# Vector-engine tail reordered: scaling of the down-projection results interleaved with the activation quantisation

A Trainium2 kernel in raw Bass, reviewed for correctness before it was run.

## The reference

~~~python
import numpy as np
import jax
import jax.numpy as jnp
def _softmax(x, axis=-1):
    return jax.nn.softmax(x, axis=axis)
def _gelu(x):
    return jax.nn.gelu(x, approximate=True)
def _silu(x):
    return jax.nn.silu(x)
def _sigmoid(x):
    return jax.nn.sigmoid(x)
def _layernorm(x, axis=-1, eps=1e-05):
    m = jnp.mean(x, axis=axis, keepdims=True)
    v = jnp.var(x, axis=axis, keepdims=True)
    return (x - m) / jnp.sqrt(v + eps)
def _scatter_add(tgt, idx, src, axis=0):
    return tgt.at[idx].add(src)
def _segment_sum(src, seg, n):
    return jax.ops.segment_sum(src, seg, n)
kernel_name = 'mk_vit_tower_d1_tok_img1024_r4_b172aa'
def setup_inputs(seed: int=0):
    np.random.seed(seed)
    _w = jnp.asarray
    def _rec_inputs():
        import jax
        import jax.numpy as jnp
        _rk = jax.random.key(seed)
        x = -0.000392918 + 0.999932 * jax.random.normal(jax.random.fold_in(_rk, 1), (8, 256, 256, 1), jnp.float32)
        return x
    x = _rec_inputs()
    def _L0_tok_setup():
        import jax, jax.numpy as jnp
        import numpy as np
        INV_SQRT2 = 0.7071067811865476
        LEVEL = 3
        def _split(x, axis):
            ax = axis % x.ndim
            sl0 = [slice(None)] * x.ndim
            sl0[ax] = slice(0, None, 2)
            sl1 = [slice(None)] * x.ndim
            sl1[ax] = slice(1, None, 2)
            x0, x1 = (x[tuple(sl0)], x[tuple(sl1)])
            return ((x0 + x1) * INV_SQRT2, (x0 - x1) * INV_SQRT2)
        def _merge(lo, hi, axis):
            ax = axis % lo.ndim
            e = (lo + hi) * INV_SQRT2
            o = (lo - hi) * INV_SQRT2
            s = jnp.stack([e, o], axis=ax + 1)
            shape = list(lo.shape)
            shape[ax] *= 2
            return s.reshape(shape)
        def _dwt2(x):
            lo, hi = _split(x, -1)
            a, h = _split(lo, -2)
            v, d = _split(hi, -2)
            return (a, h, v, d)
        def _idwt2(a, h, v, d):
            lo = _merge(a, h, -2)
            hi = _merge(v, d, -2)
            return _merge(lo, hi, -1)
        key = jax.random.key(seed)
        ks = jax.random.split(key, 8)
        B, H, W = (16, 256, 256)
        x = jax.random.normal(ks[0], (B, H, W, 1), dtype=jnp.float32)
        na = H // 8 * (W // 8)
        n2 = H // 4 * (W // 4)
        n1 = H // 2 * (W // 2)
        scale = 0.02
        Wa = jax.random.normal(ks[1], (na, 1), dtype=jnp.float32) * scale
        ba = jnp.zeros((1,), jnp.float32)
        Wd1 = jax.random.normal(ks[2], (3 * na, 3), dtype=jnp.float32) * scale
        bd1 = jnp.zeros((3,), jnp.float32)
        Wd2 = jax.random.normal(ks[3], (3 * n2, 3), dtype=jnp.float32) * scale
        bd2 = jnp.zeros((3,), jnp.float32)
        Wd3 = jax.random.normal(ks[4], (3 * n1, 3), dtype=jnp.float32) * scale
        bd3 = jnp.zeros((3,), jnp.float32)
        return {'x': x, 'Wa': Wa, 'ba': ba, 'Wd1': Wd1, 'bd1': bd1, 'Wd2': Wd2, 'bd2': bd2, 'Wd3': Wd3, 'bd3': bd3}
    _L0_tok_all = _L0_tok_setup()
    _L0_tok_in = {k: v for k, v in _L0_tok_all.items() if k in ('Wa', 'ba', 'Wd1', 'bd1', 'Wd2', 'bd2', 'Wd3', 'bd3')}
    del _L0_tok_all
    def _L0_attn_setup():
        import jax, jax.numpy as jnp
        import numpy as np
        D_MODEL = 256
        D_HIDDEN = 64
        key = jax.random.key(seed)
        ks = jax.random.split(key, 10)
        B, T = (4, 1024)
        s = lambda fan_in: 1.0 / np.sqrt(fan_in)
        return {'x': jax.random.normal(ks[0], (B, T, D_MODEL), dtype=jnp.float32), 'A': jnp.log(jnp.arange(1, D_HIDDEN + 1, dtype=jnp.float32)), 'Wb': jax.random.uniform(ks[1], (D_MODEL, D_HIDDEN), jnp.float32, -s(D_MODEL), s(D_MODEL)), 'bb': jax.random.uniform(ks[2], (D_HIDDEN,), jnp.float32, -s(D_MODEL), s(D_MODEL)), 'Wc': jax.random.uniform(ks[3], (D_HIDDEN, D_MODEL), jnp.float32, -s(D_HIDDEN), s(D_HIDDEN)), 'bc': jax.random.uniform(ks[4], (D_MODEL,), jnp.float32, -s(D_HIDDEN), s(D_HIDDEN)), 'Wd': jax.random.uniform(ks[5], (D_MODEL, D_MODEL), jnp.float32, -s(D_MODEL), s(D_MODEL)), 'bd': jax.random.uniform(ks[6], (D_MODEL,), jnp.float32, -s(D_MODEL), s(D_MODEL)), 'Wdelta': jax.random.uniform(ks[7], (D_MODEL, D_HIDDEN), jnp.float32, -s(D_MODEL), s(D_MODEL)), 'bdelta': jax.random.uniform(ks[8], (D_HIDDEN,), jnp.float32, -s(D_MODEL), s(D_MODEL))}
    _L0_attn_all = _L0_attn_setup()
    _L0_attn_in = {k: v for k, v in _L0_attn_all.items() if k in ('A', 'Wb', 'bb', 'Wc', 'bc', 'Wd', 'bd', 'Wdelta', 'bdelta')}
    del _L0_attn_all
    def _L0_ffn_setup():
        import jax, jax.numpy as jnp
        import numpy as np
        QMAX = 127.0
        def _ste_round(v):
            return v + jax.lax.stop_gradient(jnp.round(v) - v)
        def _act_fake_quant(x, clip_factor):
            scale = jax.nn.sigmoid(clip_factor) * jnp.max(jnp.abs(x)) / QMAX
            return jnp.clip(_ste_round(x / scale), -QMAX - 1.0, QMAX) * scale
        def _weight_fake_quant(w):
            scale = jnp.max(jnp.abs(w), axis=1, keepdims=True) / QMAX
            return jnp.clip(_ste_round(w / scale), -QMAX - 1.0, QMAX) * scale
        key = jax.random.key(seed)
        k1, k2, k3, k4 = jax.random.split(key, 4)
        B, S, H, I = (8, 2048, 256, 704)
        return {'x': jax.random.normal(k1, (B, S, H), dtype=jnp.float32), 'clip_x': jnp.full((1,), 4.0, dtype=jnp.float32), 'clip_down': jnp.full((1,), 4.0, dtype=jnp.float32), 'w_gate': jax.random.normal(k2, (I, H), dtype=jnp.float32) * 0.02, 'w_up': jax.random.normal(k3, (I, H), dtype=jnp.float32) * 0.02, 'w_down': jax.random.normal(k4, (H, I), dtype=jnp.float32) * 0.02}
    _L0_ffn_all = _L0_ffn_setup()
    _L0_ffn_in = {k: v for k, v in _L0_ffn_all.items() if k in ('clip_x', 'clip_down', 'w_gate', 'w_up', 'w_down')}
    del _L0_ffn_all
    return {'x': x, 'L0_tok_Wa': _L0_tok_in['Wa'], 'L0_tok_ba': _L0_tok_in['ba'], 'L0_tok_Wd1': _L0_tok_in['Wd1'], 'L0_tok_bd1': _L0_tok_in['bd1'], 'L0_tok_Wd2': _L0_tok_in['Wd2'], 'L0_tok_bd2': _L0_tok_in['bd2'], 'L0_tok_Wd3': _L0_tok_in['Wd3'], 'L0_tok_bd3': _L0_tok_in['bd3'], 'L0_attn_A': _L0_attn_in['A'], 'L0_attn_Wb': _L0_attn_in['Wb'], 'L0_attn_bb': _L0_attn_in['bb'], 'L0_attn_Wc': _L0_attn_in['Wc'], 'L0_attn_bc': _L0_attn_in['bc'], 'L0_attn_Wd': _L0_attn_in['Wd'], 'L0_attn_bd': _L0_attn_in['bd'], 'L0_attn_Wdelta': _L0_attn_in['Wdelta'], 'L0_attn_bdelta': _L0_attn_in['bdelta'], 'L0_ffn_clip_x': _L0_ffn_in['clip_x'], 'L0_ffn_clip_down': _L0_ffn_in['clip_down'], 'L0_ffn_w_gate': _L0_ffn_in['w_gate'], 'L0_ffn_w_up': _L0_ffn_in['w_up'], 'L0_ffn_w_down': _L0_ffn_in['w_down']}
def reference(x, L0_tok_Wa, L0_tok_ba, L0_tok_Wd1, L0_tok_bd1, L0_tok_Wd2, L0_tok_bd2, L0_tok_Wd3, L0_tok_bd3, L0_attn_A, L0_attn_Wb, L0_attn_bb, L0_attn_Wc, L0_attn_bc, L0_attn_Wd, L0_attn_bd, L0_attn_Wdelta, L0_attn_bdelta, L0_ffn_clip_x, L0_ffn_clip_down, L0_ffn_w_gate, L0_ffn_w_up, L0_ffn_w_down):
    import jax
    import jax.numpy as jnp
    def _L0_tok_ref(x, Wa, ba, Wd1, bd1, Wd2, bd2, Wd3, bd3):
        import jax, jax.numpy as jnp
        import numpy as np
        INV_SQRT2 = 0.7071067811865476
        LEVEL = 3
        def _split(x, axis):
            ax = axis % x.ndim
            sl0 = [slice(None)] * x.ndim
            sl0[ax] = slice(0, None, 2)
            sl1 = [slice(None)] * x.ndim
            sl1[ax] = slice(1, None, 2)
            x0, x1 = (x[tuple(sl0)], x[tuple(sl1)])
            return ((x0 + x1) * INV_SQRT2, (x0 - x1) * INV_SQRT2)
        def _merge(lo, hi, axis):
            ax = axis % lo.ndim
            e = (lo + hi) * INV_SQRT2
            o = (lo - hi) * INV_SQRT2
            s = jnp.stack([e, o], axis=ax + 1)
            shape = list(lo.shape)
            shape[ax] *= 2
            return s.reshape(shape)
        def _dwt2(x):
            lo, hi = _split(x, -1)
            a, h = _split(lo, -2)
            v, d = _split(hi, -2)
            return (a, h, v, d)
        def _idwt2(a, h, v, d):
            lo = _merge(a, h, -2)
            hi = _merge(v, d, -2)
            return _merge(lo, hi, -1)
        img = x[..., 0]
        B = img.shape[0]
        details = []
        cur = img
        for _ in range(LEVEL):
            cur, h, v, d = _dwt2(cur)
            details.append((h, v, d))
        aw = jax.nn.sigmoid(cur.reshape(B, -1) @ Wa + ba)
        rec = cur * aw[:, :, None]
        det_params = [(Wd1, bd1), (Wd2, bd2), (Wd3, bd3)]
        for (h, v, d), (Wd, bd) in zip(reversed(details), det_params):
            flat = jnp.stack([h, v, d], axis=1).reshape(B, -1)
            w = jax.nn.softmax(flat @ Wd + bd, axis=-1)
            rec = _idwt2(rec, h * w[:, 0, None, None], v * w[:, 1, None, None], d * w[:, 2, None, None])
        return rec
    def _L0_attn_ref(x, A, Wb, bb, Wc, bc, Wd, bd, Wdelta, bdelta):
        import jax, jax.numpy as jnp
        import numpy as np
        D_MODEL = 256
        D_HIDDEN = 64
        delta = jax.nn.softplus(jnp.einsum('btc,ch->bth', x, Wdelta) + bdelta)
        A_log = -jax.nn.softplus(A)
        A_bar_log = delta * A_log
        B_bar = delta * (jnp.einsum('btc,ch->bth', x, Wb) + bb)
        A_log_cum = jnp.clip(jnp.cumsum(A_bar_log, axis=1), -20.0, 20.0)
        A_log_cum_shifted = jnp.concatenate([jnp.zeros_like(A_log_cum[:, :1, :]), A_log_cum[:, :-1, :]], axis=1)
        B_shift = B_bar * jnp.exp(-A_log_cum_shifted)
        h = jnp.exp(A_log_cum) * jnp.cumsum(B_shift, axis=1)
        out = jnp.einsum('bth,hc->btc', h, Wc) + bc + jnp.einsum('btc,cd->btd', x, Wd) + bd
        return out
    def _L0_ffn_ref(x, clip_x, clip_down, w_gate, w_up, w_down):
        import jax, jax.numpy as jnp
        import numpy as np
        QMAX = 127.0
        def _ste_round(v):
            return v + jax.lax.stop_gradient(jnp.round(v) - v)
        def _act_fake_quant(x, clip_factor):
            scale = jax.nn.sigmoid(clip_factor) * jnp.max(jnp.abs(x)) / QMAX
            return jnp.clip(_ste_round(x / scale), -QMAX - 1.0, QMAX) * scale
        def _weight_fake_quant(w):
            scale = jnp.max(jnp.abs(w), axis=1, keepdims=True) / QMAX
            return jnp.clip(_ste_round(w / scale), -QMAX - 1.0, QMAX) * scale
        xq = _act_fake_quant(x, clip_x[0])
        gate = jnp.einsum('bsh,ih->bsi', xq, _weight_fake_quant(w_gate))
        up = jnp.einsum('bsh,ih->bsi', xq, _weight_fake_quant(w_up))
        h = _act_fake_quant(jax.nn.silu(gate) * up, clip_down[0])
        return jnp.einsum('bsi,hi->bsh', h, _weight_fake_quant(w_down))
    h = _L0_tok_ref(x, L0_tok_Wa, L0_tok_ba, L0_tok_Wd1, L0_tok_bd1, L0_tok_Wd2, L0_tok_bd2, L0_tok_Wd3, L0_tok_bd3)
    h = h + _L0_attn_ref(_layernorm(h, axis=-1), L0_attn_A, L0_attn_Wb, L0_attn_bb, L0_attn_Wc, L0_attn_bc, L0_attn_Wd, L0_attn_bd, L0_attn_Wdelta, L0_attn_bdelta)
    h = h + _L0_ffn_ref(_layernorm(h, axis=-1), L0_ffn_clip_x, L0_ffn_clip_down, L0_ffn_w_gate, L0_ffn_w_up, L0_ffn_w_down)
    return h
_drawn_inputs = setup_inputs
def setup_inputs(seed=0):
    import zlib
    import numpy as np
    out = dict(_drawn_inputs(seed))
    spreads = {'L0_tok_bd1': (0.0, 0.8), 'L0_tok_bd2': (0.0, 0.8), 'L0_tok_bd3': (0.0, 0.8)}
    factors = {'L0_attn_bc': 3.079,
     'L0_attn_bd': 5.923,
     'L0_ffn_w_gate': 8.0,
     'L0_ffn_w_up': 7.888,
     'L0_ffn_w_down': 8.0}
    for name, (base, spread) in spreads.items():
        noise = np.random.default_rng([zlib.crc32(name.encode()), seed]).standard_normal(out[name].shape)
        drawn = base * np.exp(spread * noise) if base else spread * noise
        out[name] = jnp.asarray(drawn.astype(out[name].dtype))
    for name, factor in factors.items():
        out[name] = (out[name] * factor).astype(out[name].dtype)
    return out
~~~

## The kernel before

This version passed the check below.

Parts that the change does not touch are left out, as marked.

~~~python
from contextlib import ExitStack
import concourse.bass as bass
from concourse import mybir
def build_tower(nc, x, dot_weights, mixer_weights, channel_params, row_params, gate_rows, up_rows, down_rows, out):
    fp32, bf16, i16 = mybir.dt.float32, mybir.dt.bfloat16, mybir.dt.int16
    ALU, ACT, AX = mybir.AluOpType, mybir.ActivationFunctionType, mybir.AxisListType
    ABSMAX = bass.bass_isa.ReduceOp.absmax
    P = 128
    IMAGES, T, C, _ = x.shape
    HALVES = 2
    B = IMAGES // HALVES
    S = P // B
    R = T // S
    CH = C // P
    HID = P // 2
    INTER = down_rows.shape[2] - HID
    NT = INTER // P
    REST = INTER - NT * P
    TILES = NT + 1
    BLK = 512
    NBLK = HALVES * P * R // BLK
    TPB = BLK // P
    PAIR = B // 2 * T
    QMAX = 127.0
    EPS = 1e-5
    NW = 10
    A_, V_, H_, D_ = range(4)
    REF_ORDER = (H_, V_, D_)
    with ExitStack() as ctx:
        def sb(name, shape, dt=fp32):
            return ctx.enter_context(nc.sbuf_tensor(name, shape, dt))
        def sem(name):
            return ctx.enter_context(nc.semaphore(name))
# ... lines 34 to 137 left out
        dn_row = sb("dn_row", [P, C])
        out_row = sb("out_row", [P, C])
        sig = sb("sig", [P, 3, 2])
        xmax = sb("xmax", [P, 3])
# ... lines 142 to 148 left out
        xq = state_mem.take([P, HALVES, R, C], bf16, 2)
        xqT = state_mem.take([P, NBLK, CH, BLK], bf16, 2)
        NU = NBLK * NT + NBLK // 2
        SIL, UPS = 5, 2
        silu = state_mem.take([P, SIL, BLK])
        early.clear()
        act = early.take([P, NU, BLK])
        amax = sb("amax", [P, NU // 2])
        amaxg = sb("amaxg", [P, NU // 2])
        amax1 = sb("amax1", [P, 1])
        ascale = sb("ascale", [P, 1])
        ainv = sb("ainv", [P, 1])
        raw.clear()
        act_i = raw.take([P, NU, BLK], i16, 2)
        up_s = raw.take([P, UPS, BLK])
        middle.clear()
        act_q = middle.take([P, NU, BLK], bf16, 2)
        WARM = (14, 20, 31, 6)
        NPAIR = HALVES * R // 2
        state_mem.clear()
        scaled = state_mem.take([P, 4, 2 * C])
        early.clear()
        res = early.take([P, NPAIR, 2 * C])
        bank = [ctx.enter_context(nc.psum_tensor(f"bank{n}", [P, 512], fp32)) for n in range(8)]
        OWN = [4, 0]
        def own(half, k):
            return bank[OWN[half] + k]
        def xq_bank(k, c):
            n = 6 + c if k == 0 else 6 + (k + 1) % 2
            at = 0 if k == 0 else c * BLK
            return bank[n][:, :].bitcast(bf16)[:, at:at + BLK]
        def down_bank(n, i):
            return bank[0 if (n, i) == (NPAIR - 1, 1) else n]
        x_in = [sem(f"x_in{n}") for n in range(3)]
        wT_in = sem("wT_in")
# ... lines 184 to 209 left out
        xqT_dve_ready, up_out, pool_act_ready = sem("xqT_dve_ready"), sem("up_out"), sem("pool_act_ready")
        acti_ready, actq_ready = sem("acti_ready"), sem("actq_ready")
        down_done, scaled_ready, res_ready = sem("down_done"), sem("scaled_ready"), sem("res_ready")
        dve_res_ready, stored = sem("dve_res_ready"), sem("stored")
        class Steps:
            def __init__(self, engine, semaphore):
                self.engine, self.semaphore, self.n = engine, semaphore, 0
            def mark(self, instruction):
                self.n += 1
                instruction.then_inc(self.semaphore, 1)
                return self.n
            def wait(self, n):
                self.engine.wait_ge(self.semaphore, n)
            def link(self, instruction):
                self.wait(self.mark(instruction))
        units = []
        for k in range(NBLK):
            units += [(t, k, None) for t in range(NT)]
            if k % 2:
                units.append((NT, k - 1, k))
        unit_of = {}
        for u, (t, k0, k1) in enumerate(units):
            unit_of[t, k0] = u
            if k1 is not None:
                unit_of[t, k1] = u
        UNITS_BY_BLOCK = [sum(1 for _, k0, k1 in units if max(k0, k1 or 0) <= k) for k in range(NBLK)]
        QUANT_ORDER, BLOCK_DONE = [], {}
        for k in range(NBLK):
            if k % 2 == 0:
                QUANT_ORDER.append(unit_of[NT, k])
            QUANT_ORDER += [unit_of[t, k] for t in range(NT)]
            BLOCK_DONE[k] = len(QUANT_ORDER)
        ROUND_ON_DVE = QUANT_ORDER[0:6:2] + QUANT_ORDER[6::3]
        POOL_PAIRS = (0, 1, 2, 3, 4)
        POOL_UNITS = (1, 3, 5, 7, 9, 11, 13, 15, 17, 19)
# ... lines 245 to 250 left out
        def _(sp_eng):
# ... lines 252 to 263 left out
            on_dve = 0
            for n in range(NPAIR):
                for cut in ((slice(0, 2 * C),) if n < NPAIR - 1 else (slice(0, C), slice(C, 2 * C))):
                    if n in POOL_PAIRS:
                        sp_eng.wait_ge(res_ready, POOL_PAIRS.index(n) + 1)
                    else:
                        on_dve += 1
                        sp_eng.wait_ge(dve_res_ready, on_dve)
                    sp_eng.dma_start(ov[n // (R // 2)][n % (R // 2)][:, cut], res[:, n, cut]).then_inc(stored, 16)
            sp_eng.wait_ge(stored, 16 * (NPAIR + 1))
        @block.gpsimd
        def _(pool):
            seq = Steps(pool, pool_seq)
            seq.mark(nc.gpsimd.memset(ident[:, :], 0.0))
            seq.link(nc.gpsimd.memset(ones[:, :], 1.0))
            nc.gpsimd.affine_select(out=ident[:, :], in_=ident[:, :], compare_op=ALU.not_equal, fill=1.0, base=0,
# ... lines 280 to 285 left out
            seq.link(nc.gpsimd.memset(strip_mask[:, :, :], 0.0))
            for level, (lo, hi) in enumerate(((0, 3), (3, 6), (6, NW))):
                for b in range(B):
                    step = seq.mark(nc.gpsimd.affine_select(
                        out=strip_mask[:, lo:hi, :], in_=strip_mask[:, lo:hi, :], compare_op=ALU.not_equal,
                        fill=0.5 ** (level + 1), base=-S * b, pattern=[[0, hi - lo], [-1, S]], channel_multiplier=1))
                    seq.wait(step)
            seq.mark(nc.gpsimd.memset(minus_half[:, :], -0.5))
            for k, scale in enumerate((0.25, 0.0625, 0.015625, 0.015625)):
                seq.mark(nc.gpsimd.memset(level_scale[:, k:k + 1], scale))
            seq.mark(nc.gpsimd.memset(ones3[:, :], 1.0))
            seq.link(nc.gpsimd.memset(restart[:, :], 1.0))
            seq.link(nc.gpsimd.memset(restart[:, 0:PAIR:T], 0.0))
# ... lines 299 to 312 left out
            for k in range(3):
                seq.link(nc.gpsimd.tensor_scalar(bsel[:, k, :], bpart[:, k, :], row_of3[:, k:k + 1], None, ALU.mult))
            seq.link(nc.gpsimd.tensor_tensor(bsel[:, 0, :], bsel[:, 0, :], bsel[:, 1, :], ALU.add))
            nc.gpsimd.tensor_tensor(bias3[:, :], bsel[:, 0, :], bsel[:, 2, :], ALU.add).then_inc(bias3_ready, 1)
# ... lines 317 to 324 left out
            nc.gpsimd.partition_all_reduce(gmax[:, :], xmax[:, :], P, ABSMAX).then_inc(gmax_ready, 1)
            for m, u in enumerate(POOL_UNITS):
                pool.wait_ge(silu_ready, u + 1)
                pool.wait_ge(up_out, m + 1)
                nc.gpsimd.tensor_tensor(act[:, u, :], up_s[:, m % UPS, :], silu[:, u % SIL, :],
                                        ALU.mult).then_inc(pool_act_ready, 1)
            pool.wait_ge(amax_ready, NU // 2)
            nc.gpsimd.partition_all_reduce(amaxg[:, :], amax[:, :], P, ABSMAX).then_inc(amaxg_ready, 1)
# ... lines 333 to 339 left out
        def _(pe):
# ... lines 341 to 345 left out
            def bands_transposed(half):
                pieces = [band[0][:, half, b, r * P:(r + 1) * P] for b in REF_ORDER for r in range(4)]
                pieces += [band[1][:, half, b, :] for b in REF_ORDER]
                pieces += [band[2][:, half, :, :].rearrange("p b n -> p (b n)")]
                for n, piece in enumerate(pieces):
                    if n == 0:
                        pe.wait_ge(bands[half], 1)
# ... lines 353 to 381 left out
            def ffn_weights_transposed():
                for n in range(36):
# ... lines 384 to 390 left out
                    if kind < 2:
                        src = (wg_q, wu_q)[kind][:, t, c * P:(c + 1) * P]
                    else:
                        src = wdn_q[:, c, t * P:(t + 1) * P]
                    dst = own(0, n // 8 % 4)[:, :].bitcast(bf16)[:, (n % 8) * P:(n % 8 + 1) * P]
# ... lines 396 to 404 left out
            def xn_transposed(half, g):
                for c in range(CH):
                    for i in range(4):
                        r = 4 * g + i
                        if half == 1 and r >= R - 2:
                            pe.wait_ge(xn_late_ready, r - R + 3)
                        else:
                            pe.wait_ge(xn_ready, half * R + r + 1)
                        last = transpose(own(half, 2 * g + c)[:, i * P:(i + 1) * P],
                                         xn[:, half, r, c * P:(c + 1) * P], ident[:, :])
                    last.then_inc(xnT_psum, 1)
            def projections(half):
                if half == 0:
                    pe.wait_ge(mixer_in, 16)
                pe.wait_ge(xnT_ready, 4 * half + 4)
                for k, w in enumerate((wdel_t, wb_t)):
                    for pair in range(2):
                        for c in range(CH):
# ... lines 423 to 426 left out
            MIX = [2, 3, 0, 1]
# ... lines 428 to 451 left out
            def xq_transposed(k):
# ... lines 453 to 459 left out
                for c in range(CH):
                    dst = xq_bank(k, c)
                    for i in range(TPB):
                        half, r = divmod(k * TPB + i, R)
                        last = transpose(dst[:, i * P:(i + 1) * P],
                                         xq[:, half, r, c * P:(c + 1) * P], ident16[:, :])
                    if c == CH - 1 or k == 0:
                        last.then_inc(xqT_psum, 1)
            def gate_up(u):
# ... lines 469 to 474 left out
                for kind, done in ((0, gate_done), (1, up_done)):
                    if u >= 3:
                        if kind == 0:
                            pe.wait_ge(silu_ready, u - 2)
                        elif u - 3 in POOL_UNITS:
                            pe.wait_ge(up_out, pool_units(u - 2))
                        else:
                            pe.wait_ge(act_ready, dve_units(u - 2))
                    dst = bank[2 * (u % 3) + kind]
                    for n, k in enumerate((k0,) if k1 is None else (k0, k1)):
                        for c in range(CH):
                            w = wqT[:, 12 * kind + 2 * t + c, :]
                            if k1 is None:
                                last = nc.tensor.matmul(dst[:, :], w, xqT[:, k, c, :], start=(c == 0), stop=(c == CH - 1))
                            else:
                                last = nc.tensor.matmul(dst[n * REST:(n + 1) * REST, :], w[:, 0:REST],
                                                        xqT[:, k, c, :], start=(c == 0), stop=(c == CH - 1))
                    last.then_inc(done, 1)
            wdT = wqT[:, 24:36, :].rearrange("p (t c) n -> p t (c n)", c=CH)
            def down_tile(n, i, t, start, stop):
                k = 2 * n // TPB
                q = (2 * n + i) % TPB
                rows = slice(0, P) if t < NT else slice((k % 2) * REST, (k % 2 + 1) * REST)
                return nc.tensor.matmul(down_bank(n, i)[:, i * C:(i + 1) * C],
                                        act_q[rows, unit_of[t, k], q * P:(q + 1) * P], wdT[rows, t, :],
                                        start=start, stop=stop, skip_group_check=True)
            def down_first_block():
                for m, t in enumerate((NT, *range(NT))):
                    pe.wait_ge(actq_ready, m + 1)
                    for n in range(TPB // 2):
                        for i in range(2):
                            last = down_tile(n, i, t, start=(m == 0 and i == 0), stop=(m == NT))
                        if m == NT:
                            last.then_inc(down_done, 1)
            def down(n):
                pe.wait_ge(actq_ready, BLOCK_DONE[2 * n // TPB])
                for i in range(2):
                    if (n, i) == (NPAIR - 1, 1):
                        pe.wait_ge(scaled_ready, 1)
                    for t in range(TILES):
                        last = down_tile(n, i, t, start=(t == 0), stop=(t == NT))
                    if i == 1 or n == NPAIR - 1:
                        last.then_inc(down_done, 1)
            pe.wait_ge(ident_ready, 1)
            pe.wait_ge(x_in[0], 16)
# ... lines 520 to 545 left out
            xq_transposed(0)
            for k in range(NBLK):
                first = UNITS_BY_BLOCK[k - 1] if k else 0
                for u in range(first, UNITS_BY_BLOCK[k]):
                    if u == first + 2 and k + 1 < NBLK:
                        xq_transposed(k + 1)
                    gate_up(u)
            keep_warm(WARM[2], bank[7])
            down_first_block()
            for n in range(TPB // 2, NPAIR):
                down(n)
        @block.scalar
        def _(sc):
            seq = Steps(sc, act_seq)
            def coefficients():
                sc.wait_ge(col_in, 16)
                seq.mark(nc.scalar.activation(acol[:, 3:4], cols[:, 0:1], ACT.Relu))
                seq.link(nc.scalar.activation(acol[:, 0:1], cols[:, 0:1], ACT.Abs))
                seq.link(nc.scalar.activation(acol[:, 1:2], acol[:, 0:1], ACT.Exp, scale=-1.0))
# ... lines 565 to 579 left out
            def quantise_weights(kind):
                if kind == 0:
                    sc.wait_ge(winv_ready, 1)
                if kind < 2:
                    for t in range(TILES):
                        last = nc.scalar.activation((wg_i, wu_i)[kind][:, t, :], (wg_f, wu_f)[kind][:, t, :], ACT.Copy,
                                                    scale=winv[:, kind, t:t + 1])
                else:
                    for c in range(CH):
                        last = nc.scalar.activation(wdn_i[:, c, :], wdn_f[:, c, :], ACT.Copy, scale=winv[:, 2, c:c + 1])
                last.then_inc(wi_ready, 1)
            def ffn_weights_out(groups):
# ... lines 592 to 596 left out
                if 4 in groups:
                    sc.wait_ge(dn_psum, 1)
                    nc.scalar.activation(dn_row[:, :], own(0, 1)[:, 0:C], ACT.Copy).then_inc(wqT_ready, 1)
            def normalise(norm, half, rows):
                sc.wait_ge(nmr_ready, norm * HALVES + half + 1)
# ... lines 602 to 613 left out
            def softplus(half):
                sc.wait_ge(proj_done, 2 * half + 1)
                step = seq.mark(nc.scalar.activation(za[:, half, :], own(half, 0)[:, :], ACT.Abs, bias=cols[:, 2:3]))
                nc.scalar.activation(relu[:, half, :], own(half, 0)[:, :], ACT.Relu, bias=cols[:, 2:3]).then_inc(relu_ready, 1)
                seq.wait(step)
                seq.link(nc.scalar.activation(za[:, half, :], za[:, half, :], ACT.Exp, scale=-1.0))
                nc.scalar.activation(sp[:, half, :], za[:, half, :], ACT.Ln, bias=1.0).then_inc(sp_ready, 1)
# ... lines 621 to 662 left out
            sc.wait_ge(xinv_ready, 1)
            nc.scalar.activation(xq_i[:, 0, TPB:R, :], xn[:, 0, TPB:R, :], ACT.Copy, scale=xinv[:, :]).then_inc(xqi_ready, 1)
            sc.wait_ge(xqT_psum, 1)
            nc.scalar.activation(xqT[:, 0, 0, :], xq_bank(0, 0), ACT.Copy).then_inc(xqT_ready, 1)
            sc.wait_ge(gscale_ready, 1)
            for u, (t, k0, k1) in enumerate(units):
                if u - 2 in UNITS_BY_BLOCK[0:2]:
                    xq_out(2 + UNITS_BY_BLOCK.index(u - 2))
                sc.wait_ge(gate_done, u + 1)
                if u >= SIL:
                    if u - SIL in POOL_UNITS:
                        sc.wait_ge(pool_act_ready, pool_units(u - SIL + 1))
                    else:
                        sc.wait_ge(act_ready, dve_units(u - SIL + 1))
                nc.scalar.activation(silu[:, u % SIL, :], bank[2 * (u % 3)][:, :], ACT.Silu,
# ... lines 678 to 685 left out
            sc.wait_ge(ainv_ready, 1)
            for u in QUANT_ORDER:
                if u not in ROUND_ON_DVE:
                    nc.scalar.activation(act_i[:, u, :], act[:, u, :], ACT.Copy, scale=ainv[:, :]).then_inc(acti_ready, 1)
        @block.vector
        def _(dve):
            seq = Steps(dve, dve_seq)
            tt, ts, stt = nc.vector.tensor_tensor, nc.vector.tensor_scalar, nc.vector.scalar_tensor_tensor
            def analyse_level(n, half):
                rows, width = R >> n, C >> (n + 1)
                lh = lohi[n]
                if n == 0:
                    src = xt[:, half, :, :]
                    for q in range(2 if half == 0 else 1):
                        dve.wait_ge(x_in[q if half == 0 else 2], 16)
                        rr = slice(q * R // 2, (q + 1) * R // 2) if half == 0 else slice(0, R)
                        tt(lh[:, 0, rr, :], src[:, rr, 0::2], src[:, rr, 1::2], ALU.add)
                        step = seq.mark(tt(lh[:, 1, rr, :], src[:, rr, 0::2], src[:, rr, 1::2], ALU.subtract))
                else:
                    src = band[n - 1][:, half, A_, :].rearrange("p (r c) -> p r c", r=rows)
                    tt(lh[:, 0, :, :], src[:, :, 0::2], src[:, :, 1::2], ALU.add)
                    step = seq.mark(tt(lh[:, 1, :, :], src[:, :, 0::2], src[:, :, 1::2], ALU.subtract))
                seq.wait(step)
                dst = band[n][:, half, :, :].rearrange("p b (r c) -> p b r c", c=width)
                for op, lo in ((ALU.subtract, H_), (ALU.add, A_)):
# ... lines 711 to 714 left out
            def own_strips(half):
# ... lines 716 to 719 left out
                seq.link(tt(picked[:, half, :, :].rearrange("p j s -> p (j s)"), own(half, 0)[:, 0:NW * S],
                            strip_mask[:, :, :].rearrange("p j s -> p (j s)"), ALU.mult))
                nc.vector.tensor_reduce(part[:, half, :], picked[:, half, :, :], AX.X, ALU.add).then_inc(part_ready, 1)
            def shifted_logits(half):
                dve.wait_ge(logits_done, half + 1)
                lz = own(half, 0)[:, NW * S:NW * S + NW]
                l9 = lz[:, 0:9].rearrange("p (l j) -> p l j", j=3)
                seq.mark(ts(zc[:, half, 9:10], lz[:, 9:10], -1.0, None, ALU.mult))
                seq.link(nc.vector.tensor_reduce(top[:, half, :], l9, AX.X, ALU.max))
                tt(zc[:, half, 0:9].rearrange("p (l j) -> p l j", j=3), l9,
                   top[:, half, :].unsqueeze(2).to_broadcast([P, 3, 3]), ALU.subtract).then_inc(z_ready, 1)
            def band_weights(half):
                dve.wait_ge(ez_ready, half + 1)
                e9 = ez[:, half, 0:9].rearrange("p (l j) -> p l j", j=3)
                seq.mark(ts(den[:, half, 3:4], ez[:, half, 9:10], 1.0, None, ALU.add))
                seq.link(nc.vector.tensor_reduce(den[:, half, 0:3], e9, AX.X, ALU.add))
                seq.link(nc.vector.reciprocal(rden[:, half, :], den[:, half, :]))
                seq.link(tt(rscl[:, half, :], rden[:, half, :], level_scale[:, :], ALU.mult))
                tt(wts[:, half, :].rearrange("p (l j) -> p l j", j=3), e9,
                   rscl[:, half, 0:3].unsqueeze(2).to_broadcast([P, 3, 3]), ALU.mult).then_inc(wts_ready, 1)
                dve.wait_ge(wts_ready, half + 1)
                seq.mark(ts(avg3[:, half, :], band[2][:, half, A_, :], rscl[:, half, 3:4], None, ALU.mult))
                seq.link(ts(wneg[:, half, :], wts[:, half, :], -1.0, None, ALU.mult))
            def synthesise_level(n, half):
                width = C >> (n + 1)
                bandv = band[n][:, half, :, :].rearrange("p b (r c) -> p b r c", c=width)
                avg = rec[n + 1] if n < 2 else avg3[:, half, :].unsqueeze(1)
                dst = syn[n]
                vert = vband[n][:, half, :].rearrange("p (r c) -> p r c", c=width)
                for odd, w in enumerate((wts, wneg)):
                    stt(dst[:, 0, odd::2, :], bandv[:, H_, :, :], w[:, half, 3 * n:3 * n + 1], avg, ALU.mult, ALU.add)
                dve.wait_ge(v_ready, 3 * half + 3 - n)
                for odd, w in enumerate((wts, wneg)):
                    step = seq.mark(stt(dst[:, 1, odd::2, :], bandv[:, D_, :, :], w[:, half, 3 * n + 2:3 * n + 3], vert,
                                        ALU.mult, ALU.add))
                seq.wait(step)
                full = rec[n] if n else h[:, half, :, :]
                tt(full[:, :, 0::2], dst[:, 0, :, :], dst[:, 1, :, :], ALU.add)
                seq.link(tt(full[:, :, 1::2], dst[:, 0, :, :], dst[:, 1, :, :], ALU.subtract))
            def moments(norm, half, n):
                return seq.mark(nc.vector.bn_stats(stats[:, norm, half, 2 * n:2 * n + 2, :].rearrange("p r k -> p (r k)"),
                                                   h[:, half, 2 * n:2 * n + 2, :].rearrange("p r c -> p c r")))
            def variances(norm, half, step):
                seq.wait(step)
                ts(var[:, norm, half, :], stats[:, norm, half, :, 2], 1.0 / C, EPS, ALU.mult, ALU.add).then_inc(var_ready, 1)
            def centre(norm, half):
                dve.wait_ge(rstd_ready, norm * HALVES + half + 1)
                stt(nmr[:, norm, half, :], stats[:, norm, half, :, 1], -1.0, rstd[:, norm, half, :],
                    ALU.mult, ALU.mult).then_inc(nmr_ready, 1)
            def normalise_rows(norm, rows):
                dve.wait_ge(nmr_ready, norm * HALVES + 2)
                for r in rows:
                    ts(xn[:, 1, r, :], h[:, 1, r, :], rstd[:, norm, 1, r:r + 1], nmr[:, norm, 1, r:r + 1], ALU.mult,
                       ALU.add).then_inc(xn_late_ready, 1)
            def small_coefficients():
                dve.wait_ge(acol_a, 1)
                seq.link(tt(acol[:, 4:5], acol[:, 2:3], acol[:, 3:4], ALU.add))
                ts(acol[:, 4:5], acol[:, 4:5], -1.0, None, ALU.mult).then_inc(acol_ready, 1)
                dve.wait_ge(clip_e, 1)
                seq.link(ts(sig[:, 1, :], sig[:, 0, :], 1.0, None, ALU.add))
                seq.link(nc.vector.reciprocal(sig[:, 2, :], sig[:, 1, :]))
                seq.link(ts(sig[:, 2, :], sig[:, 2, :], 1.0 / QMAX, None, ALU.mult))
            def weight_maxima(kind):
                if kind < 2:
                    dve.wait_ge((gate_in, up_in)[kind], 16)
                    src = (wg_f, wu_f)[kind][:, :, :]
                    dst = wabs[:, kind, :]
                else:
                    dve.wait_ge(down_in, 16)
                    src, dst = wdn_f[:, :, 0:INTER], wabs[:, 2, 0:CH]
                return seq.mark(nc.vector.tensor_reduce(dst, src, AX.X, ALU.max, apply_absolute_value=True))
            def weight_scales(step):
                seq.wait(step)
                for kind, n in ((0, TILES), (1, TILES), (2, CH)):
                    step = seq.mark(ts(wscale[:, kind, 0:n], wabs[:, kind, 0:n], 1.0 / QMAX, None, ALU.mult))
                seq.wait(step)
                for kind, n in ((0, TILES), (1, TILES), (2, CH)):
                    last = nc.vector.reciprocal(winv[:, kind, 0:n], wscale[:, kind, 0:n])
                last.then_inc(winv_ready, 1)
                for c in range(CH):
                    last = ts(diag[:, c, :], ident[:, :], wscale[:, 2, c:c + 1], None, ALU.mult)
                last.then_inc(diag_ready, 1)
            def clamp_weights(kind):
                dve.wait_ge(wi_ready, kind + 1)
                src, dst = ((wg_i, wg_q), (wu_i, wu_q), (wdn_i, wdn_q))[kind]
                ts(dst[:, :, :], src[:, :, :], QMAX, -QMAX - 1.0, ALU.min, ALU.max).then_inc(wq_ready, 1)
            def state_inputs(half):
                dve.wait_ge(sp_ready, half + 1)
# ... lines 808 to 811 left out
                stt(bbar[:, half, :], own(half, 1)[:, :], cols[:, 1:2], delta[:, :],
                    ALU.add, ALU.mult).then_inc(bbar_ready, 1)
                dve.wait_ge(rate_ready, half + 1)
                seq.link(nc.vector.tensor_tensor_scan(csum[:, :], restart[:, :], rate[:, :], 0.0,
                                                      ALU.mult, ALU.add))
                ts(alog[:, half, :], csum[:, :], -20.0, 20.0, ALU.max, ALU.min).then_inc(alog_ready, 1)
            def state(half):
                dve.wait_ge(edn_ready, half + 1)
                dve.wait_ge(bbar_ready, half + 1)
                seq.link(tt(bsh[:, :], bbar[:, half, :], edn[:, half, :], ALU.mult))
                seq.link(nc.vector.tensor_tensor_scan(hs[:, :], restart[:, :], bsh[:, :], 0.0,
                                                      ALU.mult, ALU.add))
                dve.wait_ge(eup_ready, half + 1)
                tt(hT[:, half, :], eup[:, half, :], hs[:, :], ALU.mult).then_inc(hT_ready, 1)
            def add_mix(half, pairs):
                for n in pairs:
# ... lines 828 to 889 left out
            seq.link(tt(gmax1[:, :], gmax[:, 0:1], gmax[:, 1:2], ALU.max))
            seq.link(stt(xscale[:, :], gmax1[:, :], gmax[:, 2:3], sig[:, 2, 0:1], ALU.max, ALU.mult))
            nc.vector.reciprocal(xinv[:, :], xscale[:, :]).then_inc(xinv_ready, 1)
            dve.wait_ge(xinv_ready, 1)
            def quantise_input(k):
                half, g = divmod(k, R // TPB)
                rows = slice(g * TPB, (g + 1) * TPB)
                if k == 1:
                    dve.wait_ge(xqi_ready, 1)
                else:
                    seq.link(ts(xq_i[:, half, rows, :], xn[:, half, rows, :], xinv[:, 0:1], None, ALU.mult))
                ts(xq[:, half, rows, :], xq_i[:, half, rows, :], QMAX, -QMAX - 1.0, ALU.min, ALU.max).then_inc(xq_ready, 1)
            quantise_input(0)
            ts(gscale[:, :, :], wscale[:, 0:2, :], xscale[:, 0:1], None, ALU.mult).then_inc(gscale_ready, 1)
            quantise_input(1)
            dve.wait_ge(xqT_psum, 2)
            nc.vector.tensor_copy(xqT[:, 0, 1, :], xq_bank(0, 1)).then_inc(xqT_dve_ready, 1)
            dve.wait_ge(gscale_ready, 1)
            quantise_input(2)
            def pair_maximum(m):
                dve.wait_ge(act_ready, dve_units(2 * m + 2))
                if pool_units(2 * m + 2):
                    dve.wait_ge(pool_act_ready, pool_units(2 * m + 2))
                nc.vector.tensor_reduce(amax[:, m:m + 1], act[:, 2 * m:2 * m + 2, :].rearrange("p a t -> p (a t)"),
                                        AX.X, ALU.max, apply_absolute_value=True).then_inc(amax_ready, 1)
            for u, (t, k0, k1) in enumerate(units):
                if u not in POOL_UNITS:
                    dve.wait_ge(silu_ready, u + 1)
                    dve.wait_ge(up_done, u + 1)
                    stt(act[:, u, :], bank[2 * (u % 3) + 1][:, :], gscale[:, 1, t:t + 1], silu[:, u % SIL, :],
                        ALU.mult, ALU.mult).then_inc(act_ready, 1)
                if u == 0:
                    quantise_input(3)
                    dve.wait_ge(xqT_psum, 3)
                    nc.vector.tensor_copy(xqT[:, 1, :, :].rearrange("p c t -> p (c t)"),
                                          bank[6][:, :].bitcast(bf16)).then_inc(xqT_dve_ready, 1)
                if u % 2 == 0 and u >= 4:
                    pair_maximum(u // 2 - 2)
            for m in (NU // 2 - 2, NU // 2 - 1):
                pair_maximum(m)
            dve.wait_ge(amaxg_ready, 1)
            seq.link(nc.vector.tensor_reduce(amax1[:, :], amaxg[:, :], AX.X, ALU.max))
            seq.link(tt(ascale[:, :], amax1[:, :], sig[:, 2, 1:2], ALU.mult))
            nc.vector.reciprocal(ainv[:, :], ascale[:, :]).then_inc(ainv_ready, 1)
            dve.wait_ge(ainv_ready, 1)
            def clamp(u):
                ts(act_q[:, u, :], act_i[:, u, :], QMAX, -QMAX - 1.0, ALU.min, ALU.max).then_inc(actq_ready, 1)
            rounded, on_act, clamped = {}, 0, 0
            for m, u in enumerate(QUANT_ORDER + [None]):
                if u in ROUND_ON_DVE:
                    rounded[u] = seq.mark(ts(act_i[:, u, :], act[:, u, :], ainv[:, 0:1], None, ALU.mult))
                if m:
                    v = QUANT_ORDER[m - 1]
                    if v in rounded:
                        seq.wait(rounded[v])
                    else:
                        on_act += 1
                        dve.wait_ge(acti_ready, on_act)
                    clamp(v)
            seq.link(ts(out_row[:, :], dn_row[:, :], ascale[:, 0:1], None, ALU.mult))
            def residual(n, first, tiles):
                half, g = divmod(n, R // 2)
                cut = slice(first * C, (first + tiles) * C)
                rows = h[:, half, 2 * g:2 * g + 2, :].rearrange("p r c -> p (r c)")[:, cut]
                step = tt(scaled[:, n % 4, cut].rearrange("p (i c) -> p i c", i=tiles),
                          down_bank(n, first)[:, cut].rearrange("p (i c) -> p i c", i=tiles),
                          out_row[:, :].unsqueeze(1).to_broadcast([P, tiles, C]), ALU.mult)
                if n in POOL_PAIRS:
                    step.then_inc(scaled_ready, 1)
                else:
                    seq.link(step)
                    step = tt(res[:, n, cut], scaled[:, n % 4, cut], rows, ALU.add)
                    step.then_inc(dve_res_ready, 1)
            for n in range(NPAIR):
                dve.wait_ge(down_done, n + 1)
                if n >= 4 and n - 4 in POOL_PAIRS:
                    dve.wait_ge(res_ready, POOL_PAIRS.index(n - 4) + 1)
                if n < NPAIR - 1:
                    residual(n, 0, 2)
            residual(NPAIR - 1, 0, 1)
            dve.wait_ge(down_done, NPAIR + 1)
            residual(NPAIR - 1, 1, 1)
def laid_out(i):
    import numpy as np
    P, C, HID = 128, 256, 64
    w3, w2, w1 = (np.asarray(i[f"L0_tok_Wd{k}"]) for k in (3, 2, 1))
    level1 = w3.reshape(3, P, P, 3).transpose(2, 0, 3, 1).reshape(P, -1)
    level2 = w2.reshape(3, 32, P, 3).transpose(2, 0, 3, 1).reshape(P, -1)
    level3 = np.zeros((4, 32, 4, 32), np.float32)
    level3[0, :, 3, :] = np.asarray(i["L0_tok_Wa"]).reshape(32, 32).T
    for k, band in enumerate((2, 1, 3)):
        level3[band, :, 0:3, :] = w1.reshape(3, 32, 32, 3)[k].transpose(1, 2, 0)
    dot_weights = np.concatenate([level1, level2, level3.reshape(P, -1)], 1)
    def by_channel(w):
        return np.asarray(w).reshape(2, P, -1).transpose(1, 0, 2).reshape(P, -1)
    mixer_weights = np.concatenate([by_channel(i["L0_attn_Wdelta"]), by_channel(i["L0_attn_Wb"]),
                                    by_channel(i["L0_attn_Wd"]), np.tile(np.asarray(i["L0_attn_Wc"]), (2, 1))], 1)
    per_channel = [np.tile(np.asarray(i[n]), P // len(i[n]))
                   for n in ("L0_attn_A", "L0_attn_bb", "L0_attn_bdelta", "L0_ffn_clip_x", "L0_ffn_clip_down")]
    rows = [np.asarray(i[n]) for n in ("L0_attn_bc", "L0_attn_bd", "L0_tok_bd3", "L0_tok_bd2", "L0_tok_bd1", "L0_tok_ba")]
    def by_tile(w):
        w = np.asarray(w)
        return np.concatenate([w, w[-HID:]]).reshape(-1, P, C).transpose(1, 0, 2)
    down = np.asarray(i["L0_ffn_w_down"])
    down = np.concatenate([down, down[:, -HID:]], 1).reshape(2, P, -1).transpose(1, 0, 2)
    return {"x": np.asarray(i["x"]), "dot_weights": dot_weights, "mixer_weights": mixer_weights,
            "channel_params": np.stack(per_channel, 1), "row_params": np.tile(np.concatenate(rows), (3, 1)),
            "gate_rows": by_tile(i["L0_ffn_w_gate"]), "up_rows": by_tile(i["L0_ffn_w_up"]), "down_rows": down}
def kernel(**inputs):
    import numpy as np
    import concourse.bacc as bacc
    from concourse.bass_utils import run_bass_kernel_spmd
    nc = bacc.Bacc("TRN2", target_bir_lowering=False, num_devices=1)
    arrays, args = {}, []
    for name, a in laid_out(inputs).items():
        a = np.ascontiguousarray(a)
        arrays[f"in_{name}"] = a
        args.append(nc.dram_tensor(f"in_{name}", a.shape, mybir.dt.from_np(a.dtype), kind="ExternalInput").ap())
    shape = inputs["x"].shape[:3]
    args.append(nc.dram_tensor("out", shape, mybir.dt.float32, kind="ExternalOutput").ap())
    build_tower(nc, *args)
    return run_bass_kernel_spmd(nc, [arrays], core_ids=[0]).results[0]["out"]
~~~

## The change

The change lets the Vector engine start on the output stage before all 22 activation units are clamped. The output row `out_row` is computed as soon as the first block is quantised. The first two down-projection pairs are scaled during the quantisation of the last block, so GpSimd can begin its residual adds and the stores can begin earlier. The per-pair waits and scaling move into a helper, `scaled_pair`, and the last pair keeps its split into two halves.

~~~diff
--- before.py
+++ after.py
@@ -933,21 +933,8 @@
             nc.vector.reciprocal(ainv[:, :], ascale[:, :]).then_inc(ainv_ready, 1)
             dve.wait_ge(ainv_ready, 1)
             def clamp(u):
                 ts(act_q[:, u, :], act_i[:, u, :], QMAX, -QMAX - 1.0, ALU.min, ALU.max).then_inc(actq_ready, 1)
-            rounded, on_act, clamped = {}, 0, 0
-            for m, u in enumerate(QUANT_ORDER + [None]):
-                if u in ROUND_ON_DVE:
-                    rounded[u] = seq.mark(ts(act_i[:, u, :], act[:, u, :], ainv[:, 0:1], None, ALU.mult))
-                if m:
-                    v = QUANT_ORDER[m - 1]
-                    if v in rounded:
-                        seq.wait(rounded[v])
-                    else:
-                        on_act += 1
-                        dve.wait_ge(acti_ready, on_act)
-                    clamp(v)
-            seq.link(ts(out_row[:, :], dn_row[:, :], ascale[:, 0:1], None, ALU.mult))
             def residual(n, first, tiles):
                 half, g = divmod(n, R // 2)
                 cut = slice(first * C, (first + tiles) * C)
                 rows = h[:, half, 2 * g:2 * g + 2, :].rearrange("p r c -> p (r c)")[:, cut]
@@ -959,14 +946,33 @@
                 else:
                     seq.link(step)
                     step = tt(res[:, n, cut], scaled[:, n % 4, cut], rows, ALU.add)
                     step.then_inc(dve_res_ready, 1)
-            for n in range(NPAIR):
+            def scaled_pair(n):
                 dve.wait_ge(down_done, n + 1)
                 if n >= 4 and n - 4 in POOL_PAIRS:
                     dve.wait_ge(res_ready, POOL_PAIRS.index(n - 4) + 1)
-                if n < NPAIR - 1:
-                    residual(n, 0, 2)
+                residual(n, 0, 2)
+            rounded, on_act = {}, 0
+            for m, u in enumerate(QUANT_ORDER + [None]):
+                if u in ROUND_ON_DVE:
+                    rounded[u] = seq.mark(ts(act_i[:, u, :], act[:, u, :], ainv[:, 0:1], None, ALU.mult))
+                if m:
+                    v = QUANT_ORDER[m - 1]
+                    if v in rounded:
+                        seq.wait(rounded[v])
+                    else:
+                        on_act += 1
+                        dve.wait_ge(acti_ready, on_act)
+                    clamp(v)
+                    if m == BLOCK_DONE[0]:
+                        seq.link(ts(out_row[:, :], dn_row[:, :], ascale[:, 0:1], None, ALU.mult))
+                    for n in range(TPB // 2):
+                        if m == BLOCK_DONE[NBLK - 2] + 2 * n:
+                            scaled_pair(n)
+            for n in range(TPB // 2, NPAIR - 1):
+                scaled_pair(n)
+            dve.wait_ge(down_done, NPAIR)
             residual(NPAIR - 1, 0, 1)
             dve.wait_ge(down_done, NPAIR + 1)
             residual(NPAIR - 1, 1, 1)
 def laid_out(i):
~~~

## The check

The check is the build for the chip, then a run in the instruction-level simulator with its race detector on. The run must end, and the outputs must be finite and agree with the reference within bounds. The ways it can end:

A. it passes
B. a data race: two accesses to the same memory (SBUF, PSUM or DRAM) that nothing orders, a PSUM bank conflict among them
C. a semaphore race: a wait that different increments can meet, or an increment or clear that is not ordered with a wait and can change what the wait sees
D. deadlock or hang: instructions wait on each other for ever, whether the build finds the cycle, the simulator stops, or the run times out
E. NaN or inf turns up in an output or on the way
F. wrong values: finite, but they differ from the reference by more than the check allows
G. a read of memory that was never written or still holds another tile's data, or an access out of bounds
H. the build refuses the kernel: no space, an operand or instruction that the hardware rules do not allow, or a check of the builder such as low-precision accumulation
I. the chip stops the program with an error

## The review, before the run

Sizes: R = 8, NBLK = 4, TPB = 4, NT = 5, NU = 22, NPAIR = 8. `BLOCK_DONE` is 6, 11, 17, 22. The early calls therefore happen at m = 17 (pair 0) and m = 19 (pair 1), and pairs 2 to 6 follow the loop.

**Deadlock.** At m = 17 the Vector engine has issued 17 clamps. `down_first_block` needs only `actq_ready` 1 to 6 to deliver `down_done` 1 and 2. Nothing shown in that path waits on later Vector work. `down(7)` waits for `scaled_ready` ≥ 1, which pair 0 gives. `down_done` totals 2 + 5 + 2 = 9, matching the final wait for NPAIR + 1. Safe.

**PSUM.** Pair n lives in bank n, and pair 0 is read after its last matmul increments `down_done`. The second half of pair 7 reuses bank 0 behind `pe.wait_ge(scaled_ready, 1)`. PE works in other banks meanwhile. Safe.

**`res` over `act`.** Both start at the head of `early`, and each slot is 2048 bytes, so `res[:, n]` covers `act[:, n]`. Pool may now write `res` 0 and 1 while rounding still runs. Units 0 and 1 sit at positions 1 and 2 of `QUANT_ORDER`. The Vector engine has already waited on `acti_ready` or `rounded[v]` for both before pair 0 increments `scaled_ready`. The units still unrounded at m = 17 are 16 to 20, far beyond those slots. Safe.

**`scaled` over `state_mem`.** Its 8 KiB falls on `xq`-era storage. Those readers finished before `amaxg_ready`, so writing it earlier is harmless.

**`out_row`.** It is written at m = 6 with `seq.link`, well before its first reader. `dn_row` and `ascale` are ready by then, with the same ordering as before. The extra `dve_seq` step stays in program order, so the `rounded[v]` waits remain valid.

**`scaled` slot reuse: least trusted.** There are four slots, indexed `n % 4`. For pairs in `POOL_PAIRS` = (0..4), Pool reads the slot to form `res` and then increments `res_ready`. The Vector engine must wait for that before overwriting the slot:

- pair 4, slot 0, needs `res_ready` ≥ 1: present in `scaled_pair(4)`;
- pair 5, slot 1, needs ≥ 2: present;
- pair 6, slot 2, needs ≥ 3: present;
- pair 7, slot 3, needs ≥ 4, because Pool reads pair 3 from slot 3.

The old loop ran over `range(NPAIR)`. At n = 7 it still executed `dve.wait_ge(res_ready, POOL_PAIRS.index(n - 4) + 1)`, skipping only the residual call. The new loop stops at `NPAIR - 1`. The tail has `dve.wait_ge(down_done, NPAIR)` followed directly by `residual(NPAIR - 1, 0, 1)`, which writes `scaled[:, 3, 0:C]`. The `res_ready` ≥ 4 wait is gone.

No other path supplies that ordering. The strongest wait by the Vector engine on Pool at this stage is 3, from pair 6. `down_done` comes from PE, whose only related wait is `scaled_ready` ≥ 1. The fourth `res_ready` goes to SP, whose `stored` count returns only to SP. `residual(7, 1, 1)` writes the other half of slot 3 with only `down_done` ≥ 9 in front of it.

So Pool's read of slot 3 for pair 3 and the Vector write for pair 7 are unordered: a write-after-read hazard in SBUF. In time, Pool will often be done by then, because pair 6 takes two Vector operations after `res_ready` 3. The values could therefore come out right, but a race detector that follows semaphore order should reject it. Pool's code for these pairs is not shown. The `res_ready` counting and the old guards make a read of `scaled[:, n % 4, :]` the only sensible reading.

**Numerics and shapes.** The operations, operands and dtypes are unchanged. Every `scaled` slot is written before it is read.

Chances: A 8%, B 87%, C 1%, D 1%, E 0.5%, F 1.5%, G 0.5%, H 0.3%, I 0.2%.

Forecast: B.

## The result

The version failed with a data race.

~~~text
RaceCondition: Single-core race (core 0)
WRITE(state_mem) without proper synchronization with prior op READ(state_mem) which is Pool instruction #71, but this WRITE is only synchronized with Pool instructions through #70.
Prior Instruction I-234 :  PL TensorTensor wait:S[scaled_ready]>=4 out=[dt.float32@early_set+1536:[[14208, 128], [1, 512]]] in=[dt.float32@state_mem_set+1536:[[11264, 128], [1, 512]], dt.float32@h0_set+1536:[[4096, 128], [1, 512]]] op=AluOpType.add  update:S[res_ready]++1
Current Instruction I-1659 : DVE TensorTensor wait:S[down_done]>=8 out=[dt.float32@state_mem_set+1536:[[11264, 128], [1, 256]]] in=[dt.float32@bank7_set:[[512, 128], [1, 256]], dt.float32@out_row_set:[[256, 128], [1, 256]]] op=AluOpType.mult  update:S[dve_seq]++1
~~~

## The repair

A later version passed the same check. Against the failing version:

~~~diff
--- before.py
+++ after.py
@@ -941,22 +941,24 @@
                 step = tt(scaled[:, n % 4, cut].rearrange("p (i c) -> p i c", i=tiles),
                           down_bank(n, first)[:, cut].rearrange("p (i c) -> p i c", i=tiles),
                           out_row[:, :].unsqueeze(1).to_broadcast([P, tiles, C]), ALU.mult)
                 if n in POOL_PAIRS:
                     step.then_inc(scaled_ready, 1)
                 else:
                     seq.link(step)
                     step = tt(res[:, n, cut], scaled[:, n % 4, cut], rows, ALU.add)
                     step.then_inc(dve_res_ready, 1)
+            def slot_free(n):
+                if n >= 4 and n - 4 in POOL_PAIRS:
+                    dve.wait_ge(res_ready, POOL_PAIRS.index(n - 4) + 1)
             def scaled_pair(n):
                 dve.wait_ge(down_done, n + 1)
-                if n >= 4 and n - 4 in POOL_PAIRS:
-                    dve.wait_ge(res_ready, POOL_PAIRS.index(n - 4) + 1)
+                slot_free(n)
                 residual(n, 0, 2)
             rounded, on_act = {}, 0
             for m, u in enumerate(QUANT_ORDER + [None]):
                 if u in ROUND_ON_DVE:
                     rounded[u] = seq.mark(ts(act_i[:, u, :], act[:, u, :], ainv[:, 0:1], None, ALU.mult))
                 if m:
                     v = QUANT_ORDER[m - 1]
                     if v in rounded:
                         seq.wait(rounded[v])
@@ -966,18 +968,19 @@
                     clamp(v)
                     if m == BLOCK_DONE[0]:
                         seq.link(ts(out_row[:, :], dn_row[:, :], ascale[:, 0:1], None, ALU.mult))
                     for n in range(TPB // 2):
                         if m == BLOCK_DONE[NBLK - 2] + 2 * n:
                             scaled_pair(n)
             for n in range(TPB // 2, NPAIR - 1):
                 scaled_pair(n)
             dve.wait_ge(down_done, NPAIR)
+            slot_free(NPAIR - 1)
             residual(NPAIR - 1, 0, 1)
             dve.wait_ge(down_done, NPAIR + 1)
             residual(NPAIR - 1, 1, 1)
 def laid_out(i):
     import numpy as np
     P, C, HID = 128, 256, 64
     w3, w2, w1 = (np.asarray(i[f"L0_tok_Wd{k}"]) for k in (3, 2, 1))
     level1 = w3.reshape(3, P, P, 3).transpose(2, 0, 3, 1).reshape(P, -1)
     level2 = w2.reshape(3, 32, P, 3).transpose(2, 0, 3, 1).reshape(P, -1)
~~~

## Which parts matter

Each of these was run through the same check:

- only the part of the repair at lines 950 to 953 (from `def scaled_pair(n):`) of the failing version: failed with a data race, as before

## Why

The fault is a guard that vanished when a loop was shortened. `scaled` has four slots, indexed `n % 4`, and the Vector engine fills pair 7 into the slot that pair 3 used. For pairs in `POOL_PAIRS = (0, 1, 2, 3, 4)`, the Pool engine reads the slot and writes `res`. The Vector engine must see that read finish before it refills the slot.

In the version before, the loop was `for n in range(NPAIR)`. Its body ran `dve.wait_ge(down_done, n + 1)` for every n up to 7, and the `res_ready` wait for n from 4 to 7. Only the call `residual(n, 0, 2)` was held back by `if n < NPAIR - 1`. At n = 7 the loop therefore waited for `res_ready` ≥ 4 before `residual(NPAIR - 1, 0, 1)`.

The changed code moves both waits into `scaled_pair` and calls it for pairs 0 to 6. For pair 7 it writes `dve.wait_ge(down_done, NPAIR)` and goes straight to `residual(NPAIR - 1, 0, 1)`. The `down_done` half of the old trip was carried over and the `res_ready` half was not.

The tool message fits with numbers. A slot holds 2 * C = 512 elements, so slot 3 starts at element 1536, the offset in `state_mem_set+1536`. The Pool instruction waits on `scaled_ready` ≥ 4 and writes `early_set+1536`, which is `res[:, 3, :]`. It also reads `h0_set+1536`, which is rows 6 and 7 of half 0. That is pair 3.

The Vector instruction waits on `down_done` ≥ 8, reads `bank7_set` and writes 256 columns. That is the first half of pair 7.

The last Pool wait in front of it comes from `scaled_pair(6)`, which asks for `res_ready` ≥ 3. The message says the same: the write is synchronised through Pool instruction #70, while the read is #71. Pool's loop is left out above, so naming #70 as pair 2's add is an inference from the counts.

No other chain covers the gap. `down_done` comes from PE, and PE's wait on this side is `pe.wait_ge(scaled_ready, 1)`, an increment made by the Vector engine itself. SP waits on `res_ready`, but the SP code shown increments `stored` only, and no Vector code shown in this stage waits on it.

The repair puts the guard into `slot_free(n)` and calls it in two places. The call that cures is `slot_free(NPAIR - 1)` after `dve.wait_ge(down_done, NPAIR)`. It waits for `POOL_PAIRS.index(3) + 1` = 4. The Pool add that reads slot 3 carries a `res_ready` increment, as `update:S[res_ready]++1` in the message shows; its wait on `scaled_ready` ≥ 4 points to the fourth. This is a real ordering of the read before the write, not a way of quieting the detector. It also covers `residual(NPAIR - 1, 1, 1)`, which writes the other half of the slot later on the same engine.

The new wait closes no cycle, and the repaired version passed. The Pool add needs `scaled_ready` ≥ 4, which the Vector engine gives at pair 3, earlier in its own order.

The edit from `def scaled_pair(n):` only moves the same wait behind a name for pairs 0 to 6. The run of that part alone failed with a data race as before. The definition of `slot_free` is needed merely so that the later call has something to call.

The rest of the reordering stays in the version that passed: the early pairs at m = 17 and m = 19, and `out_row` computed at m = 6. It is not the cause.

The evidence does not show whether the values were wrong in the failing run.

## On a chip

It can do harm on a chip: if the Vector engine writes pair 7 into slot 3 before Pool has read it, `res[:, 3, :]` is built wholly or partly from pair 7's products, and wrong rows are stored with nothing in the code shown to report it. This rests on the code and on the Trainium skill's "Trainium Architecture — The Big Picture", which says that engines run in parallel and synchronise only through semaphores. How often the timing would allow it is not shown.

## The review in hindsight

The review was right in letter and cause. The deciding step was to list every reuse of a `scaled` slot with the `res_ready` count it needs. It then compared the last row with the two loop bounds: "At n = 7 it still executed `dve.wait_ge(res_ready, POOL_PAIRS.index(n - 4) + 1)`, skipping only the residual call." That separates the trip of the old loop from the call inside it.

It then closed the alternative orderings through PE and SP before forecasting, so the missing wait could not be excused by a longer chain. The tool's message names the same pair of accesses: Pool's read of slot 3 for pair 3 and the Vector write for pair 7. It also found the early pairs and the reuse of `act` storage by `res` safe, and the repaired version, which keeps both, passed.

## What to carry to other kernels

When a loop's last trip is peeled off or its body becomes a helper, list everything that trip did, waits included, and find each item again in the new code. A trip whose main call was skipped may still have carried a wait that later code depended on. For a rotating buffer, write down for each reuse the semaphore value that frees the slot, and check the last reuse by number: here 4 was needed and only 3 had been waited for.
